# A change to a kernel

A Trainium2 kernel in raw Bass. Each change is traced through the code before it is run; then its result is given, and at the end why.

## The inputs

From the reference program:

~~~python
kernel_name = 'mk_conv_seq_d1_conv_nchw256_r2_f9725c'
_drawn_inputs = setup_inputs
def setup_inputs(seed: int=0):
    np.random.seed(seed)
    _w = jnp.asarray
    def _rec_inputs():
        import jax
        import jax.numpy as jnp
        _gk = jax.random.key(seed)
        x = -0.0002928 + 1 * jax.random.normal(jax.random.fold_in(_gk, 1), (4, 128, 32, 32), jnp.float32)
        return x
    x = _rec_inputs()
    def _L0_conv_setup():
        import jax, jax.numpy as jnp
        import numpy as np
        DIM = 128
        GROUPS = 32
        EPS = 1e-06
        key = jax.random.key(seed)
        ks = jax.random.split(key, 7)
        B, C, H, W = (4, DIM, 32, 32)
        s = 1.0 / np.sqrt(C)
        return {'x': jax.random.normal(ks[0], (B, C, H, W), dtype=jnp.float32), 'gamma': jnp.ones((C,), dtype=jnp.float32), 'beta': jnp.zeros((C,), dtype=jnp.float32), 'w_qkv': jax.random.normal(ks[1], (3 * C, C), dtype=jnp.float32) * s, 'b_qkv': jnp.zeros((3 * C,), dtype=jnp.float32), 'w_proj': jax.random.normal(ks[2], (C, C), dtype=jnp.float32) * s, 'b_proj': jnp.zeros((C,), dtype=jnp.float32)}
    _L0_conv_all = _L0_conv_setup()
    _L0_conv_in = {k: v for k, v in _L0_conv_all.items() if k in ('gamma', 'beta', 'w_qkv', 'b_qkv', 'w_proj', 'b_proj')}
    del _L0_conv_all
    return {'x': x, 'L0_conv_gamma': _L0_conv_in['gamma'], 'L0_conv_beta': _L0_conv_in['beta'], 'L0_conv_w_qkv': _L0_conv_in['w_qkv'], 'L0_conv_b_qkv': _L0_conv_in['b_qkv'], 'L0_conv_w_proj': _L0_conv_in['w_proj'], 'L0_conv_b_proj': _L0_conv_in['b_proj']}
def setup_inputs(seed=0):
    import zlib
    import numpy as np
    out = dict(_drawn_inputs(seed))
    spreads = {'L0_conv_gamma': (1.0, 0.2),
     'L0_conv_beta': (0.0, 0.1),
     'L0_conv_b_qkv': (0.0, 0.1),
     'L0_conv_b_proj': (0.0, 0.1)}
    factors = {}
    for name, (base, spread) in spreads.items():
        noise = np.random.default_rng([zlib.crc32(name.encode()), seed]).standard_normal(out[name].shape)
        drawn = base * np.exp(spread * noise) if base else spread * noise
        out[name] = jnp.asarray(drawn.astype(out[name].dtype))
    for name, factor in factors.items():
        out[name] = (out[name] * factor).astype(out[name].dtype)
    return out
~~~

## The kernel

This version passes the check below. Parts that the changes do not touch are left out, as marked.

~~~python
from contextlib import ExitStack
import math
import concourse.bass as bass
from concourse import mybir
# ... lines 5 to 10 stand in the diff
P = 128
B = 4
N = 1024
GROUP = 4
EPS = 1e-6
HALF = 512
TILES = N // P
CT = HALF // P
G = B * TILES
SLOTS = 2
RING = 4
PT_RING = 6
LAG = 4
LAST = G - 1
Z_BOUND = math.sqrt(GROUP * N)
# ... lines 26 to 34 stand in the diff
    out_d = out.rearrange("b c h w -> b c (h w)")
    col = lambda v: v.rearrange("(c a) -> c a", a=1)
    with ExitStack() as ctx:
        def sb(name, shape, dt=F32):
            return ctx.enter_context(nc.sbuf_tensor(name, shape, dt))
        def pb(name, shape, dt=F32):
            return ctx.enter_context(nc.psum_tensor(name, shape, dt))
        def sem(name):
            return ctx.enter_context(nc.semaphore(name))
        x_sb = sb("x_sb", [P, B * N])
# ... lines 45 to 61 stand in the diff
        group_sum = sb("group_sum", [P, P // GROUP])
        minus_half = sb("minus_half", [P, 1])
# ... lines 64 to 73 stand in the diff
        a_max = sb("a_max", [P, 4])
        w_max = sb("w_max", [P, 4])
        a_inv = sb("a_inv", [P, 1])
        w_inv = sb("w_inv", [P, 1])
        a_hi = sb("a_hi", [P, P], F16)
        a_lo = sb("a_lo", [P, P], F16)
        w_hi = sb("w_hi", [P, P], F16)
        w_lo = sb("w_lo", [P, P], F16)
        esc = sb("esc", [P, 1])
        neg_esc = sb("neg_esc", [P, 1])
        bn = sb("bn", [P, B, 2, 6])
        bn_seen = sb("bn_seen", [P, 1])
        chan_mv = sb("chan_mv", [P, B, 2])
        dev = sb("dev", [P, B])
        var_in = sb("var_in", [P, B])
# ... lines 89 to 94 stand in the diff
        t_hi = sb("t_hi", [P, B * N], F16)
        t_lo = sb("t_lo", [P, B * N], F16)
        v_hi = sb("v_hi", [P, B * N], F16)
# ... lines 98 to 101 left out
        rinv = sb("rinv", [P, G])
# ... lines 103 to 105 left out
        ident16 = sb("ident16", [P, P], F16)
        oT_sb = sb("oT_sb", [P, 2, P])
        out_sb = sb("out_sb", [P, B * N])
        scores = pb("scores", [P, SLOTS, N])
        o_ps = pb("o_ps", [P, 2, HALF])
        misc = pb("misc", [P, 2, HALF])
# ... lines 112 to 135 stand in the diff
        amax_psum = sem("amax_psum")
# ... lines 137 to 142 stand in the diff
        ainv_ready = sem("ainv_ready")
        ahi_ready = sem("ahi_ready")
# ... lines 145 to 151 stand in the diff
        winv_ready = sem("winv_ready")
        whi_ready = sem("whi_ready")
        w_ready = sem("w_ready")
# ... lines 155 to 159 left out
        var_psum = sem("var_psum")
# ... lines 161 to 169 stand in the diff
        v_psum = sem("v_psum")
# ... lines 171 to 184 left out
        ident16_ready = sem("ident16_ready")
# ... lines 186 to 188 left out
        turned = sem("turned")
# ... lines 190 to 211 stand in the diff
                b, s = divmod(first, TILES)
                sp.wait_ge(out_ready, first + tiles)
                sp.dma_start(out_d[b, :, s * P:(s + tiles) * P],
                             out_sb[:, first * P:(first + tiles) * P]).then_inc(stored, 16)
            for g in range(G):
                wait(sp, pv_ready, g - PT_RING + 1)
                if g < LAST - 1:
                    sp.wait_ge(phi_ready, g + 1)
                    sp.dma_start(ptT[:, g % PT_RING, 0], p_hl[:, g % RING, 0], transpose=True
                                 ).then_inc(hi_transposed[g % RING], 16)
                if g < LAST:
                    sp.wait_ge(plo_ready, g + 1)
# ... lines 224 to 228 left out
            for first in range(G - 2 * CT, G - CT, CT):
                store(first, CT)
            store(G - CT, CT - 1)
            store(G - 1, 1)
# ... lines 233 to 262 stand in the diff
            def p_low(g):
                pool.wait_ge(phi_ready, g + 1)
# ... lines 265 to 280 stand in the diff
                    power(b + 2)
                    normalise(b + 2, 0)
                if b >= 1 and b + 1 < B:
                    if s == 0:
                        normalise(b + 1, 1)
                    if s in (1, 3):
                        z_high(b + 1, s // 2)
                    if s in (2, 4):
                        z_low(b + 1, s // 2 - 1)
# ... lines 290 to 316 stand in the diff
                                     scale=esc[:], accum_out=row_sum[:, g:g + 1]).then_inc(exp_ready, 1)
            def p_high(g):
# ... lines 319 to 344 stand in the diff
            act.wait_ge(pv_ready, LAST - PT_RING + 1)
            act.wait_ge(hi_moved, 1)
            nc.scalar.activation(ptT[:, LAST % PT_RING, 0].rearrange("p k q -> p (k q)"), turned_half(LAST, 0), ACT.Copy
                                 ).then_inc(hi_moved, 1)
        @block.vector
        def _(dve):
            def channel_stats(b, half):
                if b == 0:
                    dve.wait_ge(x_first[half], 16)
                else:
# ... lines 355 to 376 stand in the diff
                nc.vector.tensor_scalar(dev[:, b:b + 1], chan_mv[:, b, 0:1], stat(b, 0), None, ALU.subtract
                                        ).then_inc(dev_ready, 1)
                nc.vector.tensor_scalar(neg_mean[:, b:b + 1], stat(b, 0), -1.0, None, ALU.mult
                                        ).then_inc(mean_ready, 1)
                dve.wait_ge(dev_ready, b + 1)
                nc.vector.tensor_scalar(var_in[:, b:b + 1], dev[:, b:b + 1], dev[:, b:b + 1], chan_mv[:, b, 1:2],
                                        ALU.mult, ALU.add).then_inc(var_ready, 1)
            def group_var(b):
                dve.wait_ge(var_psum, b + 1)
# ... lines 386 to 395 stand in the diff
                nc.vector.tensor_tensor(v_lo[:, cols], misc[:, half], v_hi[:, cols], ALU.subtract
                                        ).then_inc(vlo_ready, 1)
            def maxima(g):
                dve.wait_ge(scores_ready, g + 1)
# ... lines 400 to 405 stand in the diff
                dve.wait_ge(exp_ready, g + 1)
                nc.vector.reciprocal(rinv[:, g:g + 1], row_sum[:, g:g + 1]).then_inc(rinv_ready, 1)
# ... lines 408 to 436 stand in the diff
            dve.wait_ge(cabs_ready, 1)
            dve.wait_ge(amax_row, 1)
            nc.vector.scalar_tensor_tensor(out=a_max[:, 0:1], in0=c_abs[:], scalar=1.0 / C_PER_A, in1=a_rowmax[:],
# ... lines 440 to 500 stand in the diff
                if done >= 0:
# ... lines 502 to 504 left out
                    add_input(done)
# ... lines 506 to 520 stand in the diff
                        channel_stats(b + 2, s // 4)
# ... lines 522 to 540 left out
            nc.vector.tensor_tensor(p_hl[:, LAST % RING, 1], probs[:, LAST % RING], p_hl[:, LAST % RING, 0],
                                    ALU.subtract).then_inc(plo_ready, 1)
# ... lines 543 to 553 left out
        def _(pe):
            def group_mean(b):
                pe.wait_ge(chan_ready, b + 1)
                nc.tensor.matmul(stat(b, 0), group_avg[:], chan_mv[:, b, 0:1], start=True, stop=True
                                 ).then_inc(mean_psum, 1)
            def group_var(b):
                pe.wait_ge(var_ready, b + 1)
                nc.tensor.matmul(stat(b, 1), group_avg[:], var_in[:, b:b + 1], start=True, stop=True
# ... lines 562 to 571 stand in the diff
                    cols = slice(first, first + P)
                    dst = misc[:, half, k * P:(k + 1) * P]
                    nc.tensor.matmul(dst, z_hi[:, cols], w_hi[:], start=True, stop=False)
                    nc.tensor.matmul(dst, z_hi[:, cols], w_lo[:], start=False, stop=False)
                    last = nc.tensor.matmul(dst, z_lo[:, cols], w_hi[:], start=False, stop=True)
# ... lines 577 to 588 stand in the diff
                    nc.tensor.matmul(dst, t_hi[:, rows], z_lo[:, cols], start=False, stop=False)
                    last = nc.tensor.matmul(dst, t_lo[:, rows], z_hi[:, cols], start=False, stop=True)
                last.then_inc(scores_ready, 1)
            def values(g):
# ... lines 593 to 599 left out
                dst = o_ps[:, g % 2, 0:P]
# ... lines 601 to 614 left out
            def turn_high(g):
                pe.wait_ge(phi_ready, g + 1)
                for k in range(TILES):
                    last = nc.tensor.transpose(turned_half(g, 0)[:, k * P:(k + 1) * P],
                                               p_hl[:, g % RING, 0, k * P:(k + 1) * P], ident16[:])
                last.then_inc(hi_turned, 1)
# ... lines 621 to 684 stand in the diff
                if s == 6 and b + 2 < B:
                    pe.wait_ge(vlo_ready, b * 2 + 2)
                    group_var(b + 2)
                if s == 6 and b + 1 < B:
                    pe.wait_ge(mean_ready, min(b + 3, B))
                    pe.wait_ge(vlo_ready, b * 2 + 1)
                    t_products(b + 1, 0)
                if s == 7 and b + 1 < B:
                    pe.wait_ge(vareps_ready, min(b + 3, B))
                    pe.wait_ge(vlo_ready, b * 2 + 2)
                    t_products(b + 1, 1)
            pe.wait_ge(ident16_ready, 1)
# ... lines 697 to 730 left out
~~~

## The check

Each version is built for the chip and then run in the instruction-level simulator with its race detector on. The run must end, and the outputs must be finite and agree with the reference within bounds. A version can fail by a data race, a semaphore race, a deadlock, NaN or inf, wrong values, a read of memory that it has not written, or a refusal by the build. The simulator fills memory that was never written with NaN and refuses most reads of bytes that still belong to an earlier tile. The race detector takes semaphore waits and drains, with what follows from them, as order. Queue order serves between TensorE's matmuls and transposes, except in the row-tile case below; on another engine it does not order a compute instruction's write after an earlier compute instruction's read, whatever the distance. It also counts as data races, when nothing orders them, two engines on one PSUM bank and 32-partition quadrant, reads included; two matmuls from different row tiles of one tiling mode into one bank and quadrant; and two Pool instructions in which different Q7 cores both read or both write the same 16 partitions, the cores being counted from each operand's start partition. A wait on an engine's compute instruction covers its earlier compute instructions. Most reads of SBUF or PSUM bytes last written under another tensor's name are refused, padding included.

## Change 1, to the kernel above

~~~diff
--- before.py
+++ after.py
@@ -5,6 +5,7 @@
 ALU = mybir.AluOpType
 ACT = mybir.ActivationFunctionType
 F32 = mybir.dt.float32
+BF16 = mybir.dt.bfloat16
 F16 = mybir.dt.float16
 U32 = mybir.dt.uint32
 AX_X = mybir.AxisListType.X
@@ -26,9 +27,12 @@
 T_MAX = 2.0
 C_PER_A = P * Z_BOUND
 V_MAX = 4.0
-WARM_UP = 6
+FIRST_WARM = 5
+SECOND_WARM = 3
+WARM_UP = 4
 KEEP_WARM = 4
 TINY = 1e-30
+G_TINY = 1e-12
 LOG2_P = 10
 def attention_block(nc, x, gamma, beta, w_qkv, b_qkv, w_proj, b_proj, out):
     x_d = x.rearrange("b c h w -> b c (h w)")
@@ -45,17 +49,22 @@
         wqkv_sb = sb("wqkv_sb", [P, 3, P])
         wp_sb = sb("wp_sb", [P, P])
         gamma_c = sb("gamma_c", [P, 1])
-        gamma_row = sb("gamma_row", [P, P])
         beta_c = sb("beta_c", [P, 1])
-        g_diag = sb("g_diag", [P, P])
+        g_diag = sb("g_diag", [P, P], BF16)
+        g_max = sb("g_max", [P, 2])
+        g_inv = sb("g_inv", [P, 1])
+        gs = sb("gs", [P, 1])
+        s2 = sb("s2", [P, 1])
+        esc_s = sb("esc_s", [P, 2])
+        w_out = sb("w_out", [P, 1])
         bq_c = sb("bq_c", [P, 1])
         bv_c = sb("bv_c", [P, 1])
         bp_c = sb("bp_c", [P, 1])
         ident32 = sb("ident32", [P, P])
         ones16 = sb("ones16", [P, P], F16)
-        ones32 = sb("ones32", [P, P])
-        a_diag = sb("a_diag", [P, P])
-        w_diag = sb("w_diag", [P, P])
+        onesb = sb("onesb", [P, P], BF16)
+        a_diag = sb("a_diag", [P, P], BF16)
+        w_diag = sb("w_diag", [P, P], BF16)
         warm = sb("warm", [P, HALF], F16)
         zero32 = sb("zero32", [P, P])
         group_avg = sb("group_avg", [P, P])
@@ -64,10 +73,10 @@
         wpT = sb("wpT", [P, P])
         a_raw = sb("a_raw", [P, P])
         w_raw = sb("w_raw", [P, P])
-        a_mat = sb("a_mat", [P, P])
-        w_mat = sb("w_mat", [P, P])
         c_raw = sb("c_raw", [P, 1])
         c_abs = sb("c_abs", [P, 1])
+        nmr = sb("nmr", [P, 2])
+        w_n = sb("w_n", [P, P])
         ct = sb("ct", [P, 1])
         bo = sb("bo", [P, 1])
         a_rowmax = sb("a_rowmax", [P, 1])
@@ -89,6 +98,7 @@
         neg_mean = sb("neg_mean", [P, B])
         var_eps = sb("var_eps", [P, B])
         rstd = sb("rstd", [P, B])
+        rg = sb("rg", [P, B])
         z32 = sb("z32", [P, N])
         z_hi = sb("z_hi", [P, B * N], F16)
         z_lo = sb("z_lo", [P, B * N], F16)
@@ -112,24 +122,34 @@
         x_first = [sem("x_first0"), sem("x_first1")]
         x_rest = [sem(f"x_rest{b}") for b in range(1, B)]
         wqk_loaded = sem("wqk_loaded")
-        wvp_loaded = sem("wvp_loaded")
+        wv_loaded = sem("wv_loaded")
+        wp_loaded = sem("wp_loaded")
         gcol_loaded = sem("gcol_loaded")
         gdiag_ready = sem("gdiag_ready")
-        grow_psum = sem("grow_psum")
-        grow_ready = sem("grow_ready")
+        gmax_psum = sem("gmax_psum")
+        gmax_all = sem("gmax_all")
+        gmax_safe = sem("gmax_safe")
+        ginv_ready = sem("ginv_ready")
+        gs_ready = sem("gs_ready")
+        s2_ready = sem("s2_ready")
+        escs_ready = sem("escs_ready")
+        wout_ready = sem("wout_ready")
         c_loaded = sem("c_loaded")
         o_loaded = sem("o_loaded")
         zeroed = sem("zeroed")
         consts = sem("consts")
         const_dve = sem("const_dve")
         const_warm = sem("const_warm")
+        half_ready = sem("half_ready")
         a_psum = sem("a_psum")
         c_psum = sem("c_psum")
         wpT_psum = sem("wpT_psum")
         w_psum = sem("w_psum")
         bo_psum = sem("bo_psum")
         araw_ready = sem("araw_ready")
-        amat_ready = sem("amat_ready")
+        esc_ready = sem("esc_ready")
+        bo_ready = sem("bo_ready")
+        ct_ready = sem("ct_ready")
         amax_row = sem("amax_row")
         adiag_ready = sem("adiag_ready")
         wdiag_ready = sem("wdiag_ready")
@@ -137,6 +157,8 @@
         wmax_psum = sem("wmax_psum")
         craw_ready = sem("craw_ready")
         cabs_ready = sem("cabs_ready")
+        nmr_ready = sem("nmr_ready")
+        wn_ready = sem("wn_ready")
         amax_ready = sem("amax_ready")
         amax_all = sem("amax_all")
         amax_safe = sem("amax_safe")
@@ -145,7 +167,6 @@
         a_ready = sem("a_ready")
         wpT_ready = sem("wpT_ready")
         wraw_ready = sem("wraw_ready")
-        wmat_ready = sem("wmat_ready")
         wmax_ready = sem("wmax_ready")
         wmax_all = sem("wmax_all")
         wmax_safe = sem("wmax_safe")
@@ -161,9 +182,11 @@
         mean_ready = sem("mean_ready")
         vareps_ready = sem("vareps_ready")
         rstd_ready = sem("rstd_ready")
+        rg_ready = sem("rg_ready")
         z_ready = sem("z_ready")
         zhi_ready = sem("zhi_ready")
         zlo_ready = sem("zlo_ready")
+        z_second = sem("z_second")
         t_psum = sem("t_psum")
         thi_ready = sem("thi_ready")
         tlo_ready = sem("tlo_ready")
@@ -190,22 +213,28 @@
         out_ready = sem("out_ready")
         stored = sem("stored")
         def stat(b, which):
-            return o_ps[:, 0, 2 * P + which:2 * P + which + 1] if b < 2 else misc[:, which, 0:1]
+            return o_ps[:, b, 3 * P + which:3 * P + which + 1] if b < 2 else misc[:, which, 0:1]
         def turned_half(g, which):
             return scores[:, g % SLOTS, which * HALF:(which + 1) * HALF].bitcast(F16)
+        def z_part(b, half):
+            return b * 2 + half if b else 1
+        def t_part(b, half):
+            return b * 2 + half + 2
         def wait(eng, s, value):
             if value > 0:
                 eng.wait_ge(s, value)
         block = ctx.enter_context(nc.Block())
         @block.sync
         def _(sp):
-            for half in range(2):
-                cols = slice(half * HALF, (half + 1) * HALF)
-                sp.dma_start(x_sb[:, cols], x_d[0, :, cols]).then_inc(x_first[half], 16)
-            sp.dma_start(beta_c[:], col(beta)).then_inc(c_loaded, 16)
-            sp.dma_start(bq_c[:], col(b_qkv[0:P])).then_inc(c_loaded, 16)
+            w_d = w_qkv.rearrange("(t o) c -> o t c", t=3)
+            sp.dma_start(gamma_c[:], col(gamma)).then_inc(gcol_loaded, 16)
+            sp.dma_start(x_sb[:, 0:HALF], x_d[0, :, 0:HALF]).then_inc(x_first[0], 16)
+            sp.dma_start(wp_sb[:], w_proj).then_inc(wp_loaded, 16)
+            sp.dma_start(wqkv_sb[:, 2], w_d[:, 2]).then_inc(wv_loaded, 16)
+            sp.dma_start(bv_c[:], col(b_qkv[2 * P:3 * P])).then_inc(o_loaded, 16)
+            sp.dma_start(bp_c[:], col(b_proj)).then_inc(o_loaded, 16)
             sp.wait_ge(wqk_loaded, 16)
-            sp.wait_ge(gcol_loaded, 16)
+            sp.wait_ge(x_first[0], 16)
             for b in range(1, B):
                 sp.dma_start(x_sb[:, b * N:(b + 1) * N], x_d[b]).then_inc(x_rest[b - 1], 16)
             def store(first, tiles):
@@ -233,30 +262,39 @@
             sp.wait_ge(stored, 16 * (G // CT + 1))
         @block.gpsimd
         def _(pool):
+            pool.dma_start(bq_c[:], col(b_qkv[0:P])).then_inc(c_loaded, 16)
             nc.gpsimd.memset(zero32[:], 0.0).then_inc(zeroed, 1)
             pool.wait_ge(zeroed, 1)
             nc.gpsimd.affine_select(out=ident32[:], in_=zero32[:], compare_op=ALU.not_equal, fill=1.0, base=0,
                                     pattern=[[-1, P]], channel_multiplier=1).then_inc(consts, 1)
-            pool.dma_start(bv_c[:], col(b_qkv[2 * P:3 * P])).then_inc(o_loaded, 16)
-            pool.dma_start(bp_c[:], col(b_proj)).then_inc(o_loaded, 16)
+            pool.dma_start(beta_c[:], col(beta)).then_inc(c_loaded, 16)
             def power(b):
                 pool.wait_ge(vareps_ready, b + 1)
                 nc.gpsimd.tensor_tensor(rstd[:, b:b + 1], var_eps[:, b:b + 1], minus_half[:], ALU.pow
                                         ).then_inc(rstd_ready, 1)
+                pool.wait_ge(rstd_ready, b + 1)
+                pool.wait_ge(gs_ready, 1)
+                nc.gpsimd.tensor_tensor(rg[:, b:b + 1], rstd[:, b:b + 1], gs[:], ALU.mult).then_inc(rg_ready, 1)
+            def shift(b):
+                pool.wait_ge(rg_ready, b + 1)
+                pool.wait_ge(mean_ready, b + 1)
+                nc.gpsimd.tensor_tensor(nmr[:, b:b + 1], neg_mean[:, b:b + 1], rg[:, b:b + 1], ALU.mult
+                                        ).then_inc(nmr_ready, 1)
             def normalise(b, half):
-                pool.wait_ge(rstd_ready, b + 1)
+                pool.wait_ge(rg_ready, b + 1)
                 pool.wait_ge(zlo_ready, b * 2)
                 cols = slice(half * HALF, (half + 1) * HALF)
                 nc.gpsimd.tensor_scalar(z32[:, cols], x_sb[:, b * N + half * HALF:b * N + (half + 1) * HALF],
-                                        neg_mean[:, b:b + 1], rstd[:, b:b + 1], ALU.add, ALU.mult
+                                        neg_mean[:, b:b + 1], rg[:, b:b + 1], ALU.add, ALU.mult
                                         ).then_inc(z_ready, 1)
             def z_high(b, half):
                 cols = slice(half * HALF, (half + 1) * HALF)
-                pool.wait_ge(z_ready, b * 2 + half + 1)
+                pool.wait_ge(z_ready, z_part(b, half))
                 nc.gpsimd.tensor_copy(z_hi[:, b * N + half * HALF:b * N + (half + 1) * HALF], z32[:, cols]
                                       ).then_inc(zhi_ready, 1)
             def z_low(b, half):
                 to = slice(b * N + half * HALF, b * N + (half + 1) * HALF)
+                pool.wait_ge(z_ready, z_part(b, half))
                 pool.wait_ge(zhi_ready, b * 2 + half + 1)
                 nc.gpsimd.tensor_tensor(z_lo[:, to], z32[:, half * HALF:(half + 1) * HALF], z_hi[:, to],
                                         ALU.subtract).then_inc(zlo_ready, 1)
@@ -265,16 +303,37 @@
                 wait(pool, lo_transposed[g % RING], 16 * (g // RING))
                 nc.gpsimd.tensor_tensor(p_hl[:, g % RING, 1], probs[:, g % RING], p_hl[:, g % RING, 0],
                                         ALU.subtract).then_inc(plo_ready, 1)
-            pool.wait_ge(const_dve, 2)
+            pool.wait_ge(ginv_ready, 1)
+            nc.gpsimd.tensor_tensor(gs[:], gamma_c[:], g_inv[:], ALU.mult).then_inc(gs_ready, 1)
+            nc.gpsimd.tensor_tensor(s2[:], g_max[:, 1:2], g_max[:, 1:2], ALU.mult).then_inc(s2_ready, 1)
+            pool.wait_ge(s2_ready, 1)
+            nc.gpsimd.tensor_scalar(esc_s[:, 0:1], s2[:], 1.0 / math.sqrt(P), None, ALU.mult).then_inc(escs_ready, 1)
+            nc.gpsimd.tensor_scalar(esc_s[:, 1:2], s2[:], -1.0 / math.sqrt(P), None, ALU.mult
+                                    ).then_inc(escs_ready, 1)
+            pool.wait_ge(half_ready, 1)
             power(0)
+            shift(0)
+            nc.gpsimd.tensor_scalar(z32[:, HALF:N], x_sb[:, HALF:N], neg_mean[:, 0:1], rg[:, 0:1],
+                                    ALU.add, ALU.mult).then_inc(z_second, 1)
+            pool.wait_ge(wmax_ready, 1)
+            nc.gpsimd.tensor_scalar(w_diag[:], ident32[:], w_max[:, 0:1], None, ALU.mult).then_inc(wdiag_ready, 1)
+            pool.wait_ge(winv_ready, 1)
+            pool.wait_ge(wraw_ready, 1)
+            nc.gpsimd.tensor_tensor(w_out[:], w_max[:, 2:3], g_max[:, 1:2], ALU.mult).then_inc(wout_ready, 1)
+            nc.gpsimd.tensor_scalar(w_n[:], w_raw[:], w_inv[:], None, ALU.mult).then_inc(wn_ready, 1)
+            pool.wait_ge(wn_ready, 1)
+            nc.gpsimd.tensor_copy(w_hi[:], w_n[:]).then_inc(whi_ready, 1)
+            pool.wait_ge(whi_ready, 1)
+            nc.gpsimd.tensor_tensor(w_lo[:], w_n[:], w_hi[:], ALU.subtract).then_inc(w_ready, 1)
             for g in range(G):
                 b, s = divmod(g, TILES)
                 if g < LAST:
                     p_low(g)
                 if g == 1:
                     power(1)
-                    normalise(1, 0)
-                    normalise(1, 1)
+                    shift(1)
+                if g in (2, 3):
+                    normalise(1, g - 2)
                 if g in (3, 4):
                     z_low(1, g - 3)
                 if s == 7 and b + 2 < B:
@@ -290,27 +349,25 @@
         @block.scalar
         def _(act):
             w_d = w_qkv.rearrange("(t o) c -> o t c", t=3)
-            act.dma_start(gamma_c[:], col(gamma)).then_inc(gcol_loaded, 16)
+            act.dma_start(x_sb[:, HALF:N], x_d[0, :, HALF:N]).then_inc(x_first[1], 16)
             act.dma_start(wqkv_sb[:, 0:2], w_d[:, 0:2]).then_inc(wqk_loaded, 16)
-            act.dma_start(wqkv_sb[:, 2], w_d[:, 2]).then_inc(wvp_loaded, 16)
-            act.dma_start(wp_sb[:], w_proj).then_inc(wvp_loaded, 16)
             def z_high(b, half):
-                act.wait_ge(z_ready, b * 2 + half + 1)
-                nc.scalar.activation(z_hi[:, b * N + half * HALF:b * N + (half + 1) * HALF],
-                                     z32[:, half * HALF:(half + 1) * HALF], ACT.Copy).then_inc(zhi_ready, 1)
+                act.wait_ge(nmr_ready, b + 1)
+                cols = slice(b * N + half * HALF, b * N + (half + 1) * HALF)
+                nc.scalar.activation(z_hi[:, cols], x_sb[:, cols], ACT.Identity, bias=nmr[:, b:b + 1],
+                                     scale=rg[:, b:b + 1]).then_inc(zhi_ready, 1)
             def t_high(b, half):
-                act.wait_ge(t_psum, b * 2 + half + 1)
-                if b == 0 and half == 0:
-                    act.wait_ge(a_ready, 2)
-                nc.scalar.activation(t_hi[:, b * N + half * HALF:b * N + (half + 1) * HALF], misc[:, half],
-                                     ACT.Identity, bias=ct[:]).then_inc(thi_ready, 1)
+                act.wait_ge(t_psum, t_part(b, half))
+                first = P if b == 0 and half == 0 else 0
+                nc.scalar.activation(t_hi[:, b * N + half * HALF + first:b * N + (half + 1) * HALF],
+                                     misc[:, half, first:HALF], ACT.Identity, bias=ct[:]).then_inc(thi_ready, 1)
             def v_high(b, half):
                 act.wait_ge(v_psum, b * 2 + half + 1)
                 nc.scalar.activation(v_hi[:, b * N + half * HALF:b * N + (half + 1) * HALF], misc[:, half],
                                      ACT.Copy).then_inc(vhi_ready, 1)
             def exponentials(g):
                 if g == 0:
-                    act.wait_ge(a_ready, 4)
+                    act.wait_ge(esc_ready, 2)
                 act.wait_ge(bias_ready, g + 1)
                 wait(act, plo_ready, g - RING + 1)
                 nc.scalar.activation(probs[:, g % RING], scores[:, g % SLOTS], ACT.Exp, bias=exp_bias[:, g:g + 1],
@@ -319,26 +376,39 @@
                 act.wait_ge(exp_ready, g + 1)
                 wait(act, hi_transposed[g % RING], 16 * (g // RING))
                 nc.scalar.activation(p_hl[:, g % RING, 0], probs[:, g % RING], ACT.Copy).then_inc(phi_ready, 1)
-            act.wait_ge(grow_psum, 1)
-            nc.scalar.activation(gamma_row[:], scores[:, 1, HALF:HALF + P], ACT.Copy).then_inc(grow_ready, 1)
             act.wait_ge(a_psum, 1)
             nc.scalar.activation(a_raw[:], scores[:, 0, 0:P], ACT.Copy).then_inc(araw_ready, 1)
-            act.wait_ge(wpT_psum, 1)
-            nc.scalar.activation(wpT[:], scores[:, 1, 0:P], ACT.Copy).then_inc(wpT_ready, 1)
             z_high(0, 0)
             z_high(0, 1)
+            act.wait_ge(ainv_ready, 1)
+            act.wait_ge(araw_ready, 1)
+            nc.scalar.activation(a_hi[:], a_raw[:], ACT.Copy, scale=a_inv[:]).then_inc(ahi_ready, 1)
+            act.wait_ge(craw_ready, 1)
+            nc.scalar.activation(ct[:], c_raw[:], ACT.Copy, scale=a_inv[:]).then_inc(ct_ready, 1)
+            act.wait_ge(wpT_psum, 1)
+            nc.scalar.activation(wpT[:], scores[:, 1, HALF + P:HALF + 2 * P], ACT.Copy).then_inc(wpT_ready, 1)
+            act.wait_ge(t_psum, 1)
+            act.wait_ge(ct_ready, 1)
+            nc.scalar.activation(t_hi[:, 0:P], misc[:, 1, 0:P], ACT.Identity, bias=ct[:]).then_inc(thi_ready, 1)
+            t_high(0, 0)
+            act.wait_ge(amax_safe, 1)
+            act.wait_ge(escs_ready, 2)
+            nc.scalar.activation(neg_esc[:], a_max[:, 2:3], ACT.Copy, scale=esc_s[:, 1:2]).then_inc(esc_ready, 1)
+            nc.scalar.activation(esc[:], a_max[:, 2:3], ACT.Copy, scale=esc_s[:, 0:1]).then_inc(esc_ready, 1)
             act.wait_ge(w_psum, 1)
-            nc.scalar.activation(w_raw[:], scores[:, 1, HALF:HALF + P], ACT.Copy).then_inc(wraw_ready, 1)
-            t_high(0, 0)
+            nc.scalar.activation(w_raw[:], o_ps[:, 1, P:2 * P], ACT.Copy).then_inc(wraw_ready, 1)
             t_high(0, 1)
             for g in range(G):
                 b, s = divmod(g, TILES)
                 exponentials(g)
                 p_high(g)
-                if s in (1, 2):
+                if g == 1:
+                    v_high(0, 0)
+                    v_high(0, 1)
+                if s in (1, 2) and b >= 1:
                     v_high(b, s - 1)
-                if g in (3, 4):
-                    z_high(1, g - 3)
+                if g in (2, 3):
+                    z_high(1, g - 2)
                 if s in (6, 7) and b + 1 < B:
                     t_high(b + 1, s - 6)
             act.wait_ge(hi_turned, 2)
@@ -355,22 +425,24 @@
                     dve.wait_ge(x_rest[b - 1], 16)
                 nc.vector.bn_stats(bn[:, b, half, :], x_sb[:, b * N + half * HALF:b * N + (half + 1) * HALF]
                                    ).then_inc(bn_done, 1)
-                if half == 1:
+                if half == (1 if b else 0):
                     dve.wait_ge(bn_done, b * 2 + 2)
-                    nc.vector.tensor_copy(bn_seen[:], bn[:, b, 1, 0:1])
+                    nc.vector.tensor_copy(bn_seen[:], bn[:, b, half, 0:1])
                     nc.vector.bn_aggr(chan_mv[:, b], bn[:, b].rearrange("p a f -> p (a f)")).then_inc(chan_ready, 1)
-            nc.vector.memset(minus_half[:], -0.5).then_inc(const_dve, 1)
+            nc.vector.memset(minus_half[:], -0.5).then_inc(half_ready, 1)
             nc.vector.memset(ones16[:], 1.0).then_inc(const_dve, 1)
-            nc.vector.memset(ones32[:], 1.0).then_inc(const_dve, 1)
             nc.vector.memset(warm[:], 0.0).then_inc(const_warm, 1)
+            nc.vector.memset(onesb[:], 1.0).then_inc(const_dve, 1)
             dve.wait_ge(consts, 1)
             nc.vector.tensor_reduce(group_sum[:], ident32[:].rearrange("p (g j) -> p g j", j=GROUP),
                                     AX_X, ALU.add).then_inc(const_dve, 1)
-            nc.vector.tensor_copy(ident16[:], ident32[:]).then_inc(ident16_ready, 1)
-            dve.wait_ge(const_dve, 4)
+            dve.wait_ge(const_dve, 3)
             nc.vector.tensor_scalar(group_avg[:].rearrange("p (g j) -> p g j", j=GROUP),
                                     group_sum[:].unsqueeze(2).broadcast_to([P, P // GROUP, GROUP]),
                                     1.0 / GROUP, None, ALU.mult).then_inc(const_dve, 1)
+            dve.wait_ge(gcol_loaded, 16)
+            nc.vector.tensor_scalar(g_diag[:], ident32[:], gamma_c[:], None, ALU.mult).then_inc(gdiag_ready, 1)
+            nc.vector.tensor_copy(ident16[:], ident32[:]).then_inc(ident16_ready, 1)
             def group_mean(b):
                 dve.wait_ge(mean_psum, b + 1)
                 dve.wait_ge(chan_ready, b + 1)
@@ -386,10 +458,12 @@
                 nc.vector.tensor_scalar(var_eps[:, b:b + 1], stat(b, 1), EPS, None, ALU.add
                                         ).then_inc(vareps_ready, 1)
             def t_low(b, half):
-                dve.wait_ge(thi_ready, b * 2 + half + 1)
-                cols = slice(b * N + half * HALF, b * N + (half + 1) * HALF)
-                nc.vector.scalar_tensor_tensor(out=t_lo[:, cols], in0=misc[:, half], scalar=ct[:], in1=t_hi[:, cols],
-                                               op0=ALU.add, op1=ALU.subtract).then_inc(tlo_ready, 1)
+                dve.wait_ge(thi_ready, t_part(b, half))
+                first = P if b == 0 and half == 0 else 0
+                cols = slice(b * N + half * HALF + first, b * N + (half + 1) * HALF)
+                nc.vector.scalar_tensor_tensor(out=t_lo[:, cols], in0=misc[:, half, first:HALF], scalar=ct[:],
+                                               in1=t_hi[:, cols], op0=ALU.add, op1=ALU.subtract
+                                               ).then_inc(tlo_ready, 1)
             def v_low(b, half):
                 dve.wait_ge(vhi_ready, b * 2 + half + 1)
                 cols = slice(b * N + half * HALF, b * N + (half + 1) * HALF)
@@ -400,6 +474,8 @@
                 nc.vector.tensor_reduce(row_max[:, g:g + 1], scores[:, g % SLOTS], AX_X, ALU.max
                                         ).then_inc(max_ready, 1)
                 dve.wait_ge(max_ready, g + 1)
+                if g == 0:
+                    dve.wait_ge(esc_ready, 2)
                 nc.vector.tensor_scalar(exp_bias[:, g:g + 1], row_max[:, g:g + 1], neg_esc[:],
                                         LOG2_P * math.log(2.0), ALU.mult, ALU.add).then_inc(bias_ready, 1)
             def inverse_sum(g):
@@ -408,29 +484,34 @@
             def scale_output(g):
                 dve.wait_ge(pv_ready, g + 1)
                 dve.wait_ge(rinv_ready, g + 1)
+                if g == 0:
+                    dve.wait_ge(wout_ready, 1)
                 wait(dve, turned, g - 1)
-                nc.vector.tensor_scalar(oT_sb[:, g % 2], o_ps[:, g % 2, 0:P], rinv[:, g:g + 1], w_max[:, 2:3],
+                nc.vector.tensor_scalar(oT_sb[:, g % 2], o_ps[:, g % 2, 0:P], rinv[:, g:g + 1], w_out[:],
                                         ALU.mult, ALU.mult).then_inc(oT_ready, 1)
             def add_input(g):
                 dve.wait_ge(turned, g + 1)
                 cols = slice(g * P, (g + 1) * P)
                 nc.vector.scalar_tensor_tensor(out=out_sb[:, cols], in0=o_ps[:, g % 2, P:2 * P], scalar=bo[:],
                                                in1=x_sb[:, cols], op0=ALU.add, op1=ALU.add).then_inc(out_ready, 1)
-            dve.wait_ge(gcol_loaded, 16)
-            nc.vector.tensor_scalar(g_diag[:], ident32[:], gamma_c[:], None, ALU.mult).then_inc(gdiag_ready, 1)
+            channel_stats(0, 1)
             channel_stats(0, 0)
-            channel_stats(0, 1)
-            dve.wait_ge(grow_ready, 1)
+            dve.wait_ge(gmax_psum, 1)
+            nc.vector.tensor_reduce(g_max[:, 0:1], scores[:, 1, HALF:HALF + P], AX_X, ALU.max,
+                                    apply_absolute_value=True).then_inc(gmax_all, 1)
+            group_mean(0)
+            dve.wait_ge(gmax_all, 1)
+            nc.vector.tensor_scalar(g_max[:, 1:2], g_max[:, 0:1], G_TINY, None, ALU.max).then_inc(gmax_safe, 1)
+            dve.wait_ge(gmax_safe, 1)
+            nc.vector.reciprocal(g_inv[:], g_max[:, 1:2]).then_inc(ginv_ready, 1)
             dve.wait_ge(araw_ready, 1)
-            nc.vector.scalar_tensor_tensor(out=a_mat[:], in0=scores[:, 0, 0:P], scalar=gamma_c[:],
-                                           in1=gamma_row[:], op0=ALU.mult, op1=ALU.mult).then_inc(amat_ready, 1)
-            dve.wait_ge(amat_ready, 1)
-            nc.vector.tensor_reduce(a_rowmax[:], a_mat[:], AX_X, ALU.max, apply_absolute_value=True
+            nc.vector.tensor_reduce(a_rowmax[:], a_raw[:], AX_X, ALU.max, apply_absolute_value=True
                                     ).then_inc(amax_row, 1)
+            group_var(0)
             dve.wait_ge(c_psum, 1)
-            nc.vector.tensor_scalar(c_raw[:], scores[:, 0, HALF:HALF + 1], gamma_c[:], None, ALU.mult
+            dve.wait_ge(ginv_ready, 1)
+            nc.vector.tensor_scalar(c_raw[:], scores[:, 0, HALF:HALF + 1], g_inv[:], None, ALU.mult
                                     ).then_inc(craw_ready, 1)
-            group_mean(0)
             dve.wait_ge(craw_ready, 1)
             nc.vector.tensor_reduce(c_abs[:], c_raw[:], AX_X, ALU.max, apply_absolute_value=True
                                     ).then_inc(cabs_ready, 1)
@@ -440,61 +521,35 @@
                                            op0=ALU.mult, op1=ALU.max).then_inc(amax_ready, 1)
             dve.wait_ge(amax_ready, 1)
             nc.vector.tensor_scalar(a_diag[:], ident32[:], a_max[:, 0:1], None, ALU.mult).then_inc(adiag_ready, 1)
-            group_var(0)
+            dve.wait_ge(rg_ready, 1)
+            dve.wait_ge(mean_ready, 1)
+            nc.vector.tensor_scalar(z32[:, 0:HALF], x_sb[:, 0:HALF], neg_mean[:, 0:1], rg[:, 0:1],
+                                    ALU.add, ALU.mult).then_inc(z_ready, 1)
             dve.wait_ge(amax_psum, 1)
             nc.vector.tensor_reduce(a_max[:, 1:2], o_ps[:, 1, 0:P], AX_X, ALU.max).then_inc(amax_all, 1)
-            dve.wait_ge(rstd_ready, 1)
-            dve.wait_ge(mean_ready, 1)
-            for half in range(2):
-                cols = slice(half * HALF, (half + 1) * HALF)
-                nc.vector.tensor_scalar(z32[:, cols], x_sb[:, cols], neg_mean[:, 0:1], rstd[:, 0:1],
-                                        ALU.add, ALU.mult).then_inc(z_ready, 1)
             dve.wait_ge(amax_all, 1)
             nc.vector.tensor_scalar(a_max[:, 2:3], a_max[:, 1:2], 1.0 / T_MAX, TINY, ALU.mult, ALU.max
                                     ).then_inc(amax_safe, 1)
             dve.wait_ge(amax_safe, 1)
             nc.vector.reciprocal(a_inv[:], a_max[:, 2:3]).then_inc(ainv_ready, 1)
-            dve.wait_ge(ainv_ready, 1)
-            nc.vector.tensor_scalar(a_hi[:], a_mat[:], a_inv[:], None, ALU.mult).then_inc(ahi_ready, 1)
-            nc.vector.tensor_scalar(ct[:], c_raw[:], a_inv[:], None, ALU.mult).then_inc(a_ready, 1)
+            dve.wait_ge(z_ready, 1)
+            dve.wait_ge(zhi_ready, 1)
+            nc.vector.tensor_tensor(z_lo[:, 0:HALF], z32[:, 0:HALF], z_hi[:, 0:HALF], ALU.subtract
+                                    ).then_inc(zlo_ready, 1)
             dve.wait_ge(ahi_ready, 1)
-            nc.vector.scalar_tensor_tensor(out=a_lo[:], in0=a_mat[:], scalar=a_inv[:], in1=a_hi[:],
+            nc.vector.scalar_tensor_tensor(out=a_lo[:], in0=a_raw[:], scalar=a_inv[:], in1=a_hi[:],
                                            op0=ALU.mult, op1=ALU.subtract).then_inc(a_ready, 1)
-            def z_low_first(half):
-                dve.wait_ge(z_ready, half + 1)
-                dve.wait_ge(zhi_ready, half + 1)
-                cols = slice(half * HALF, (half + 1) * HALF)
-                nc.vector.tensor_tensor(z_lo[:, cols], z32[:, cols], z_hi[:, cols], ALU.subtract
-                                        ).then_inc(zlo_ready, 1)
-            z_low_first(0)
-            z_low_first(1)
-            nc.vector.tensor_scalar(esc[:], a_max[:, 2:3], 1.0 / math.sqrt(P), None, ALU.mult).then_inc(a_ready, 1)
-            nc.vector.tensor_scalar(neg_esc[:], a_max[:, 2:3], -1.0 / math.sqrt(P), None, ALU.mult
-                                    ).then_inc(a_ready, 1)
+            dve.wait_ge(z_second, 1)
+            dve.wait_ge(zhi_ready, 2)
+            nc.vector.tensor_tensor(z_lo[:, HALF:N], z32[:, HALF:N], z_hi[:, HALF:N], ALU.subtract
+                                    ).then_inc(zlo_ready, 1)
+            dve.wait_ge(thi_ready, 1)
+            nc.vector.scalar_tensor_tensor(out=t_lo[:, 0:P], in0=misc[:, 1, 0:P], scalar=ct[:], in1=t_hi[:, 0:P],
+                                           op0=ALU.add, op1=ALU.subtract).then_inc(tlo_ready, 1)
+            t_low(0, 0)
             dve.wait_ge(wraw_ready, 1)
-            nc.vector.tensor_scalar(w_mat[:], scores[:, 1, HALF:HALF + P], gamma_c[:], None, ALU.mult
-                                    ).then_inc(wmat_ready, 1)
-            dve.wait_ge(wmat_ready, 1)
-            nc.vector.tensor_reduce(w_max[:, 0:1], w_mat[:], AX_X, ALU.max, apply_absolute_value=True
+            nc.vector.tensor_reduce(w_max[:, 0:1], w_raw[:], AX_X, ALU.max, apply_absolute_value=True
                                     ).then_inc(wmax_ready, 1)
-            dve.wait_ge(wmax_ready, 1)
-            nc.vector.tensor_scalar(w_diag[:], ident32[:], w_max[:, 0:1], None, ALU.mult).then_inc(wdiag_ready, 1)
-            t_low(0, 0)
-            dve.wait_ge(wmax_psum, 1)
-            nc.vector.tensor_reduce(w_max[:, 1:2], o_ps[:, 1, P:2 * P], AX_X, ALU.max).then_inc(wmax_all, 1)
-            dve.wait_ge(wmax_all, 1)
-            nc.vector.tensor_scalar(w_max[:, 2:3], w_max[:, 1:2], 1.0 / V_MAX, TINY, ALU.mult, ALU.max
-                                    ).then_inc(wmax_safe, 1)
-            dve.wait_ge(wmax_safe, 1)
-            nc.vector.reciprocal(w_inv[:], w_max[:, 2:3]).then_inc(winv_ready, 1)
-            dve.wait_ge(winv_ready, 1)
-            nc.vector.tensor_scalar(w_hi[:], w_mat[:], w_inv[:], None, ALU.mult).then_inc(whi_ready, 1)
-            dve.wait_ge(whi_ready, 1)
-            nc.vector.scalar_tensor_tensor(out=w_lo[:], in0=w_mat[:], scalar=w_inv[:], in1=w_hi[:],
-                                           op0=ALU.mult, op1=ALU.subtract).then_inc(w_ready, 1)
-            dve.wait_ge(bo_psum, 1)
-            dve.wait_ge(o_loaded, 32)
-            nc.vector.tensor_tensor(bo[:], bp_c[:], o_ps[:, 0, 0:1], ALU.add).then_inc(w_ready, 1)
             for g in range(G):
                 b, s = divmod(g, TILES)
                 done = g - LAG - 1
@@ -506,15 +561,26 @@
                 if g >= 1:
                     inverse_sum(g - 1)
                 if g == 0:
-                    t_low(0, 1)
+                    dve.wait_ge(wmax_psum, 1)
+                    nc.vector.tensor_reduce(w_max[:, 1:2], o_ps[:, 1, 2 * P:3 * P], AX_X, ALU.max).then_inc(wmax_all, 1)
+                    dve.wait_ge(wmax_all, 1)
+                    nc.vector.tensor_scalar(w_max[:, 2:3], w_max[:, 1:2], 1.0 / V_MAX, TINY, ALU.mult, ALU.max
+                                            ).then_inc(wmax_safe, 1)
+                    dve.wait_ge(wmax_safe, 1)
+                    nc.vector.reciprocal(w_inv[:], w_max[:, 2:3]).then_inc(winv_ready, 1)
                 if g == 1:
                     channel_stats(1, 0)
+                if g == 2:
                     channel_stats(1, 1)
-                if g == 2:
+                    t_low(0, 1)
+                    dve.wait_ge(bo_psum, 1)
+                    dve.wait_ge(o_loaded, 32)
+                    nc.vector.tensor_tensor(bo[:], bp_c[:], o_ps[:, 0, 0:1], ALU.add).then_inc(bo_ready, 1)
                     group_mean(1)
-                if g == 3:
+                    v_low(0, 0)
                     group_var(1)
-                if s in (2, 3):
+                    v_low(0, 1)
+                if s in (2, 3) and b >= 1:
                     v_low(b, s - 2)
                 if b + 2 < B:
                     if s in (3 if b == 0 else 1, 4):
@@ -562,10 +628,14 @@
                                  ).then_inc(var_psum, 1)
             def t_products(b, half):
                 pe.wait_ge(zlo_ready, b * 2 + half + 1)
-                cols = slice(b * N + half * HALF, b * N + (half + 1) * HALF)
-                nc.tensor.matmul(misc[:, half], a_hi[:], z_hi[:, cols], start=True, stop=False)
-                nc.tensor.matmul(misc[:, half], a_hi[:], z_lo[:, cols], start=False, stop=False)
-                nc.tensor.matmul(misc[:, half], a_lo[:], z_hi[:, cols], start=False, stop=True).then_inc(t_psum, 1)
+                if b == 0 and half == 1:
+                    pe.wait_ge(tlo_ready, 1)
+                first = P if b == 0 and half == 0 else 0
+                cols = slice(b * N + half * HALF + first, b * N + (half + 1) * HALF)
+                dst = misc[:, half, first:HALF]
+                nc.tensor.matmul(dst, a_hi[:], z_hi[:, cols], start=True, stop=False)
+                nc.tensor.matmul(dst, a_hi[:], z_lo[:, cols], start=False, stop=False)
+                nc.tensor.matmul(dst, a_lo[:], z_hi[:, cols], start=False, stop=True).then_inc(t_psum, 1)
             def v_products(b, half):
                 for k in range(CT):
                     first = b * N + (half * CT + k) * P
@@ -577,12 +647,14 @@
                 last.then_inc(v_psum, 1)
             def score_tile(g):
                 b, s = divmod(g, TILES)
-                pe.wait_ge(tlo_ready, b * 2 + s // CT + 1)
+                pe.wait_ge(tlo_ready, t_part(b, s // CT) if g else 1)
                 wait(pe, exp_ready, g - SLOTS + 1)
                 if s == 0:
-                    pe.wait_ge(zlo_ready, b * 2 + 2)
+                    pe.wait_ge(zlo_ready, b * 2 + 2 if b else 1)
                 rows = slice(g * P, (g + 1) * P)
                 for half in range(2):
+                    if g == 0 and half == 1:
+                        pe.wait_ge(zlo_ready, 2)
                     cols = slice(b * N + half * HALF, b * N + (half + 1) * HALF)
                     dst = scores[:, g % SLOTS, half * HALF:(half + 1) * HALF]
                     nc.tensor.matmul(dst, t_hi[:, rows], z_hi[:, cols], start=True, stop=False)
@@ -621,64 +693,78 @@
             def turn(g):
                 pe.wait_ge(oT_ready, g + 1)
                 nc.tensor.transpose(o_ps[:, g % 2, P:2 * P], oT_sb[:, g % 2], ident32[:]).then_inc(turned, 1)
-            pe.wait_ge(const_dve, 5)
+            def warm_up(count):
+                for _ in range(count):
+                    nc.tensor.matmul(scores[:, 1, 0:HALF], ones16[:], warm[:], start=True, stop=True)
+            pe.wait_ge(const_warm, 1)
+            pe.wait_ge(const_dve, 1)
+            warm_up(FIRST_WARM)
+            pe.wait_ge(const_dve, 2)
             pe.wait_ge(gdiag_ready, 1)
-            nc.tensor.matmul(scores[:, 1, HALF:HALF + P], ones32[:], g_diag[:], start=True, stop=True
-                             ).then_inc(grow_psum, 1)
+            nc.tensor.matmul(scores[:, 1, HALF:HALF + P], onesb[:], g_diag[:], start=True, stop=True
+                             ).then_inc(gmax_psum, 1)
+            warm_up(SECOND_WARM)
             pe.wait_ge(wqk_loaded, 16)
+            pe.wait_ge(c_loaded, 32)
+            nc.tensor.matmul(scores[:, 0, HALF:HALF + 1], wqkv_sb[:, 1], bq_c[:], start=True, stop=False)
+            pe.wait_ge(const_dve, 4)
+            group_mean(0)
             nc.tensor.matmul(scores[:, 0, 0:P], wqkv_sb[:, 0], wqkv_sb[:, 1], start=True, stop=True
                              ).then_inc(a_psum, 1)
+            group_var(0)
             pe.wait_ge(araw_ready, 1)
-            pe.wait_ge(c_loaded, 32)
-            nc.tensor.matmul(scores[:, 0, HALF:HALF + 1], a_raw[:], beta_c[:], start=True, stop=False)
-            nc.tensor.matmul(scores[:, 0, HALF:HALF + 1], wqkv_sb[:, 1], bq_c[:], start=False, stop=True
+            nc.tensor.matmul(scores[:, 0, HALF:HALF + 1], a_raw[:], beta_c[:], start=False, stop=True
                              ).then_inc(c_psum, 1)
-            group_mean(0)
             pe.wait_ge(consts, 1)
-            pe.wait_ge(wvp_loaded, 32)
-            nc.tensor.transpose(scores[:, 1, 0:P], wp_sb[:], ident32[:]).then_inc(wpT_psum, 1)
-            group_var(0)
+            pe.wait_ge(wp_loaded, 16)
+            pe.wait_ge(gmax_all, 1)
+            nc.tensor.transpose(scores[:, 1, HALF + P:HALF + 2 * P], wp_sb[:], ident32[:]).then_inc(wpT_psum, 1)
             pe.wait_ge(adiag_ready, 1)
-            nc.tensor.matmul(o_ps[:, 1, 0:P], ones32[:], a_diag[:], start=True, stop=True).then_inc(amax_psum, 1)
+            nc.tensor.matmul(o_ps[:, 1, 0:P], onesb[:], a_diag[:], start=True, stop=True).then_inc(amax_psum, 1)
+            warm_up(WARM_UP)
+            pe.wait_ge(zlo_ready, 1)
+            pe.wait_ge(a_ready, 1)
+            nc.tensor.matmul(misc[:, 1, 0:P], a_hi[:], z_hi[:, 0:P], start=True, stop=False)
+            nc.tensor.matmul(misc[:, 1, 0:P], a_hi[:], z_lo[:, 0:P], start=False, stop=False)
+            nc.tensor.matmul(misc[:, 1, 0:P], a_lo[:], z_hi[:, 0:P], start=False, stop=True).then_inc(t_psum, 1)
+            t_products(0, 0)
             pe.wait_ge(wpT_ready, 1)
-            pe.wait_ge(grow_ready, 1)
-            nc.tensor.matmul(scores[:, 1, HALF:HALF + P], wqkv_sb[:, 2], wpT[:], start=True, stop=True
-                             ).then_inc(w_psum, 1)
-            pe.wait_ge(const_warm, 1)
-            for _ in range(WARM_UP):
-                nc.tensor.matmul(scores[:, 1, 0:HALF], ones16[:], warm[:], start=True, stop=True)
-            pe.wait_ge(a_ready, 2)
-            t_products(0, 0)
-            t_products(0, 1)
-            pe.wait_ge(wdiag_ready, 1)
-            nc.tensor.matmul(o_ps[:, 1, P:2 * P], ones32[:], w_diag[:], start=True, stop=True).then_inc(wmax_psum, 1)
-            pe.wait_ge(wraw_ready, 1)
-            pe.wait_ge(o_loaded, 32)
-            nc.tensor.matmul(o_ps[:, 0, 0:1], w_raw[:], beta_c[:], start=True, stop=False)
-            nc.tensor.matmul(o_ps[:, 0, 0:1], wpT[:], bv_c[:], start=False, stop=True).then_inc(bo_psum, 1)
+            pe.wait_ge(wv_loaded, 16)
+            pe.wait_ge(amax_all, 1)
+            nc.tensor.matmul(o_ps[:, 1, P:2 * P], wqkv_sb[:, 2], wpT[:], start=True, stop=True).then_inc(w_psum, 1)
             for g in range(G):
                 b, s = divmod(g, TILES)
+                score_tile(g)
+                if g == 0:
+                    t_products(0, 1)
+                    pe.wait_ge(wdiag_ready, 1)
+                    nc.tensor.matmul(o_ps[:, 1, 2 * P:3 * P], onesb[:], w_diag[:], start=True, stop=True
+                                     ).then_inc(wmax_psum, 1)
                 if g == 1:
-                    pe.wait_ge(wmat_ready, 1)
-                score_tile(g)
+                    pe.wait_ge(wraw_ready, 1)
+                    pe.wait_ge(o_loaded, 32)
+                    nc.tensor.matmul(o_ps[:, 0, 0:1], w_raw[:], beta_c[:], start=True, stop=False)
+                    nc.tensor.matmul(o_ps[:, 0, 0:1], wpT[:], bv_c[:], start=False, stop=True).then_inc(bo_psum, 1)
                 if g > LAG:
                     turn(g - LAG - 1)
                 if g >= LAG:
-                    if g == LAG:
+                    if g == LAG + 1:
                         pe.wait_ge(vareps_ready, 2)
                     values(g - LAG)
-                if s in (1, 2):
-                    if g < TILES:
-                        pe.wait_ge(w_ready, 2)
-                    pe.wait_ge(tlo_ready, b * 2 + s)
+                if g == 2:
+                    pe.wait_ge(w_ready, 1)
+                    for half in range(2):
+                        pe.wait_ge(tlo_ready, t_part(0, half))
+                        v_products(0, half)
+                if s in (1, 2) and b >= 1:
+                    pe.wait_ge(tlo_ready, t_part(b, s - 1))
                     v_products(b, s - 1)
-                if g in (2, 3):
-                    if g == 2:
-                        group_mean(1)
-                    else:
-                        group_var(1)
+                if g == 3:
+                    group_mean(1)
+                    pe.wait_ge(bo_ready, 1)
                     for _ in range(KEEP_WARM):
-                        nc.tensor.matmul(o_ps[:, 1, 0:HALF], ones16[:], warm[:], start=True, stop=True)
+                        nc.tensor.matmul(o_ps[:, 0, 0:HALF], ones16[:], warm[:], start=True, stop=True)
+                    group_var(1)
                 if s == 5 and b + 2 < B:
                     pe.wait_ge(vlo_ready, b * 2 + 1)
                     group_mean(b + 2)
~~~

### Trace

1. The diff in order.
- Constants: `BF16`, `FIRST_WARM`, `SECOND_WARM`, `G_TINY`.
- SBUF: `g_diag`, `a_diag`, `w_diag` and `onesb` become bf16. `gamma_row`, `a_mat`, `w_mat` and `ones32` go. `g_max`, `g_inv`, `gs`, `s2`, `esc_s`, `w_out`, `nmr`, `w_n` and `rg` come.
- Semaphores: the weight loads are split; gmax, esc, bo, ct, nmr, wn, rg and `z_second` are added.
- Helpers: `stat(b)` for b<2 moves to `o_ps` bank b, columns 384/385; `z_part` and `t_part` are new.
- DMAs: reordered over three queues.
- Pool: gamma folded into `rg`, `shift`, second half of `z32`, `w_diag`, `w_n/w_hi/w_lo`.
- ACT: `z_hi` straight from `x_sb`, `a_hi`, `ct`, `esc`, a first 128-column piece of `t_hi`.
- DVE: startup reordered; w maximum at g=0; `t_low(0,1)`, `bo` and batch-1 statistics at g=2.
- PE: startup reordered; `bo` at g=1, both `v_products(0,·)` at g=2, statistics and warm-up at g=3.

2. Algebra. z' = (x−mean)·rstd·gamma/gmax. Scores need gmax²·(A^T z' + c/gmax)·z'. `c_raw` is multiplied by `g_inv`, and `esc_s` carries `s2` = gmax²; `esc` multiplies `a_max[:, 2:3]`. For values, `w_out = w_max*g_max`, and `w_n` has no gamma. Does bf16 in the diagonals spoil this? Each column sum has one nonzero term, so gmax is only a rounded maximum, and the same rounded number serves both the division and the multiplication. The scales cancel.

3. `const_dve`: ones16 gives 1, onesb 2, group_sum 3, group_avg 4. PE waits 1 before warm-up (with `const_warm`), 2 before gmax, 4 before `group_mean(0)`. `minus_half` has its own `half_ready`. The counts agree.

4. Startup PSUM. `scores` has four banks: slot 0 halves are 0 and 1, slot 1 halves 2 and 3. gmax sits in bank 3 and warm-up in bank 2. `wpT` goes to bank 3 columns 640..767 after `gmax_all`. The c group opens in bank 1 with `start=True`, then A goes to bank 0 and statistics to `o_ps`; the closing `start=False` finds its bits set because nothing else starts in bank 1. This matches the Trainium skill's PSUM page, where the start flag clears only its own bank's bits. DVE reads c after `c_psum`; PE's next write there is `score_tile(0)`, after `adiag_ready`. Banks 2 and 3 are rewritten by `score_tile(1)`, after PE waited `wpT_ready` and `gmax_all`.

5. `o_ps` bank 1. The amax matmul is read by DVE, and PE waits `amax_all` before writing W at 128..255. ACT reads W; can the wmax matmul collide with that read? It waits `wdiag_ready`, which follows `wmax_ready`, which follows `wraw_ready`. DVE's read at g=0 precedes `channel_stats(1,1)`, whose `chan_ready` 2 gates `group_mean(1)`. `values(1)` at g=5 waits `vareps_ready` 2. Closed.

6. `o_ps` bank 0. `stat(0,·)` is read before `adiag_ready`; `bo` is written at g=1. `KEEP_WARM` overwrites all 512 columns at g=3, after `pe.wait_ge(bo_ready, 1)`. `add_input` reads `bo` on DVE itself: its wait on `turned` follows PE's `bo_ready` wait, so that read is ordered as well.

7. `misc`. The first t piece is bank 1 columns 0..127; bank 0 gets 128..511. `t_psum` counts 1, 2, 3; `t_part(0,0)`=2, `t_part(0,1)`=3, `t_part(1,0)`=4. `t_products(0,1)` rewrites bank 1 after `tlo_ready` 1, by which ACT and DVE have both read. At g=2 `v_products` waits tlo 2 and 3 for its banks. `score_tile`: g=0 needs tlo 1, g=1..3 need 2, g=4 needs 3, g=31 needs `t_part(3,1)`=9, the final count.

8. z buffers. `z_ready`: DVE gives 1, `normalise(1,0)` 2, `(1,1)` 3, so `z_part(1,0)`=2 and `z_part(1,1)`=3; after `normalise(3,1)` it is 7 = `z_part(3,1)`. Could Pool's increments satisfy DVE's earlier waits? `normalise(1)` waits `zlo_ready` 2, which follows DVE's last use. Pool's first `zlo_ready` increment follows the same wait. The second half has `z_second`. `zhi_ready` passes from ACT to Pool after `z_low(1,1)` has waited for 4. No foreign increment can meet these waits.

9. ACT's new reads. `z_high` waits `nmr_ready`, which follows `rg`, the statistics and so the x loads. `a_hi` waits `ainv_ready` and `araw_ready`; `ct` waits `craw_ready` and then `ct_ready` before use. `esc` waits `escs_ready` 2 and `amax_safe`. DVE waits `esc_ready` 2 before `neg_esc`. `nmr` has two columns, and only `shift(0)`, `shift(1)` are called. Everything read has been written.

10. Pool chain. `rg` waits `rstd_ready` and `gs_ready`; `w_n` waits `winv_ready` and `wraw_ready`; `w_lo` waits `whi_ready`. Operands are all SBUF and start at partition 0, so the same core handles the same partitions. PE's `w_ready` covers `w_hi` too.

11. Deadlock, startup. Pool stops at `winv_ready` until DVE g=0, which waits PE's wmax after `score_tile(0)` and `t_products(0,1)`. Those need zlo 2 and tlo 1 from DVE's startup; `z_second` was issued by Pool before its stop. DVE's `maxima(0)` needs `esc_ready`, issued by ACT ahead of `w_raw`. It drains.

12. Deadlock, g=1..4. ACT at g=1 stops in `v_high(0,·)` until PE g=2, which needs `w_ready` and tlo 3. tlo 3 comes from DVE g=2, needing `scores_ready` 3 (issued before PE stops) and `thi_ready` 3 (ACT startup). DVE then waits `bo_psum` (PE g=1) and `mean_psum` 2 (PE g=3, needing `exp_ready` 2, already given before ACT's stop). `v_low(0,0)` waits `vhi_ready`, now reachable; `group_var(1)` needs PE after `var_ready` 2 and `bo_ready`, both earlier on DVE. Pool g=1 waits `vareps_ready` 2, ACT g=2 waits `nmr_ready` 2 after `exponentials(2)`. PE g=4 needs `exp_ready` 3. No cycle appears. Lines 502-504 of the DVE loop are left out and unchanged.

13. Legality: bf16 with bf16 in matmul, fp32 PSUM output, per-partition scale on a Copy ACTIVATE, for which the Trainium skill's ScalarE page lists pointer scales. SBUF shrinks overall.

14. The riskiest new access is `KEEP_WARM` over bank 0, which holds `bo`; `pe.wait_ge(bo_ready, 1)` closes it. The g=1..3 interlock among four engines also resolves. No fault was found, so the forecast is a pass.

Verdict before the run: it passes the check (chance of passing: 85 in 100).

### Result

The version passed the check. It also gave the right result on a Trainium2 chip.

## Why change 1 passed

A near version failed with a data race:

~~~text
RaceCondition: Single-core race (core 0)
READ(z32) without proper synchronization with prior op WRITE(z32) which is Pool instruction #29, but this READ is only synchronized with Pool instructions through #27.
Prior Instruction I-281 :  PL TensorScalarPtr wait:S[zlo_ready]>=2 out=[dt.float32@z32_set:[[1024, 128], [1, 512]]] in=[dt.float32@x_sb_set+1024:[[4096, 128], [1, 512]], dt.float32@neg_mean_set+1:[[4, 128], [1, 1]], dt.float32@rg_set+1:[[4, 128], [1, 1]]] op0=AluOpType.add reverse0=False op1=AluOpType.mult reverse1=False apply_transpose=False is_tensor_scalar_addr=False is_scalar_tensor_tensor=False is_tensor_tensor_scan=False negate_second_output=False  update:S[z_ready]++1
[cut]
~~~

From that version to this one:

~~~diff
--- before.py
+++ after.py
@@ -295,4 +295,5 @@
             def z_low(b, half):
                 to = slice(b * N + half * HALF, b * N + (half + 1) * HALF)
+                pool.wait_ge(z_ready, z_part(b, half))
                 pool.wait_ge(zhi_ready, b * 2 + half + 1)
                 nc.gpsimd.tensor_tensor(z_lo[:, to], z32[:, half * HALF:(half + 1) * HALF], z_hi[:, to],
~~~

The easiest place to break is Pool's `z_low` for batch 1. In the old code ACT's `z_high` waited on `z_ready` and read `z32`, so `pool.wait_ge(zhi_ready, b * 2 + half + 1)` also ordered Pool's read after Pool's write of `z32`. The change makes ACT compute `z_hi` from `x_sb` behind `act.wait_ge(nmr_ready, b + 1)`. `zhi_ready` then says nothing about `z32`, and `rg` and `nmr` come from Pool instructions ahead of `normalise(1, 0)`, so a wait that follows from them does not cover it.

The near version lacks `pool.wait_ge(z_ready, z_part(b, half))`. Its message names Pool #29, I-281: it writes `z32` from `x_sb_set+1024` with `neg_mean_set+1` and `rg_set+1`, which is `normalise(1, 0)`. The reader is not printed, but the one line that differs is in `z_low`, and the call that reads this half of `z32` after this write is `z_low(1, 0)`; it was ordered only through Pool #27.

Here that wait is for 2: DVE brings `z_ready` to 1 and `normalise(1, 0)` to 2. For `z_low(1, 1)` it is 3. Batches 2 and 3 were safe anyway, since Pool's own `z_high` waits on `z_ready` and `z_low` waits on its `zhi_ready`.

The rule, from the check and the message, is that Pool's queue order alone does not order a read after Pool's earlier write; a semaphore wait or a drain must. What the near version would do on a chip is not run.

The trace in hindsight. Step 8 came nearest: it counts `z_part(1,0)`=2 and `z_part(1,1)`=3 correctly, but asks only whether foreign increments could meet a wait. It never asks what orders `z_low`'s read of `z32` once ACT stops reading it, and step 9 lists ACT's new waits without noting the order lost. Step 14 names the bank 0 warm-up as the riskiest access; that is guarded by `pe.wait_ge(bo_ready, 1)`, but it is not where the near version broke. The pass settles the startup and g=1..4 interlocks of steps 11 and 12, including the DVE loop lines left out, which step 12 relied on as unchanged.

To carry over. When a change makes one engine's copy read a different source, check every wait on that copy's semaphore that also ordered reads of the old source, same-engine Pool reads included.
